# A change to a kernel

A Trainium2 kernel in Tile for eight cores. Each change is traced through the code before it is run; then its result is given, and at the end why.

## The inputs

From the reference program:

~~~python
kernel_name = 'mk_seq_postln_d2_jaxref_r8_e5665c'
~~~

The reference program's inputs, by name, type and shape, before any split over the cores:

~~~text
L0_attn_x: bfloat16 [8, 256, 128]
L0_attn_Wq: bfloat16 [128, 1024]
L0_attn_Wkv: bfloat16 [128, 512]
L0_attn_Wo: bfloat16 [1024, 128]
L0_attn_bo: bfloat16 [128]
L0_ffn_weight: bfloat16 [128, 128]
L0_ffn_bias: bfloat16 [128]
L1_attn_w_in_local: bfloat16 [384, 128]
L1_attn_b_in_local: bfloat16 [384]
L1_attn_w_out_local: bfloat16 [128, 128]
L1_attn_b_out_local: bfloat16 [128]
L1_attn_w_in_global: bfloat16 [384, 128]
L1_attn_b_in_global: bfloat16 [384]
L1_attn_w_out_global: bfloat16 [128, 128]
L1_attn_b_out_global: bfloat16 [128]
L1_ffn_Wr: bfloat16 [128, 8]
L1_ffn_br: bfloat16 [8]
L1_ffn_W1: bfloat16 [8, 128, 256]
L1_ffn_b1: bfloat16 [8, 256]
L1_ffn_W2: bfloat16 [8, 256, 128]
L1_ffn_b2: bfloat16 [8, 128]
~~~

## The kernel

This version passes the check below.

~~~python
from concourse import mybir
import concourse.bass as bass
import numpy as np
import ml_dtypes
from concourse.replica_groups import logical_to_physical_core_id, CoreAddress, get_dma_mask_from_physical
F32 = mybir.dt.float32
F16 = mybir.dt.float16
BF = mybir.dt.bfloat16
A = mybir.AluOpType
AF = mybir.ActivationFunctionType
AX = mybir.AxisListType
ET = mybir.EngineType
def input_shard_spec():
    return {"L0_attn_x": (("core_a", "core_b", "hbm"), None, None)}
def _consts():
    p = np.arange(128)
    tok = np.arange(256)
    inv = 1.0 / 10000.0 ** (np.arange(0, 64, 2, dtype=np.float32) / np.float32(64))
    ang = (tok[None, :].astype(np.float32) * inv[p % 32][:, None].astype(np.float32)).astype(np.float64)
    cs = np.concatenate([np.cos(ang), np.sin(ang)], 1)
    ident = np.eye(128)
    seg = np.zeros((128, 8))
    for t in range(2):
        for s in range(2):
            seg[s * 64:(s + 1) * 64, t * 4 + t * 2 + s] = 1.0 / 64
    onehot = np.zeros((128, 256))
    gmask = np.zeros((128, 4))
    nmask = np.zeros((128, 128))
    for h in range(4):
        gmask[h * 32:(h + 1) * 32, h] = 1.0
        nmask[h * 4:(h + 1) * 4, h * 32:(h + 1) * 32] = 1.0
        for i in range(4):
            onehot[h * 4 + i, i * 64:(i + 1) * 64] = 1.0
    e0 = np.zeros((128, 128))
    e0[0] = 1.0
    f16 = np.concatenate([ident, seg, onehot, gmask, nmask], 1).astype(np.float16)
    cmask = np.zeros((128, 2, 128))
    cmask[:, 0, :] = ((np.arange(128) // 16) % 2 == 0)[None, :]
    cmask[:, 1, :] = ((np.arange(128) // 16) % 2 == 1)[None, :]
    cen = ident - 1.0 / 128
    sel = np.zeros((128, 8))
    for e in range(8):
        sel[8 + e, e] = 1.0
        sel[8:8 + e, e] = -1.0
    bf = np.concatenate([cen, e0, cmask.reshape(128, 256), sel], 1).astype(ml_dtypes.bfloat16)
    blk = np.zeros((128, 2, 256))
    for b in range(4):
        for el in range(2):
            blk[32 * b + 2 * b + el, el] = -1e30
            blk[32 * b + 8:32 * b + 8 + 2 * b + el, el] = -1e30
    return cs.astype(np.float16), f16, bf, blk.reshape(128, 512).astype(ml_dtypes.bfloat16)
def kernel(tc, ins, outs):
    nc = tc.nc
    V, S, G, T, D = nc.vector, nc.scalar, nc.gpsimd, nc.tensor, nc.sync
    ccs, cf, cb, cblk = _consts()
    d_cs = nc.inline_tensor(ccs, "ccs")
    d_cf, d_cb, d_blk = nc.inline_tensor(cf, "cf16"), nc.inline_tensor(cb, "cbf"), nc.inline_tensor(cblk, "cblk")
    with tc.sbuf_pool(name="sb", bufs=1) as sb, tc.sbuf_pool(name="wk", bufs=2) as wk, tc.psum_pool(name="ps", bufs=2) as ps:
        def st(shape, dt, name):
            return sb.tile(shape, dt, name=name)
        def pm(name, dt=F32):
            return ps.tile([128, 512 if dt == F32 else 1024], dt, name=name, tag="m", bufs=2)
        def psS(name):
            return ps.tile([128, 1024], F32, name=name, tag="S", bufs=2)
        def psO(name):
            return ps.tile([128, 1024], F32, name=name, tag="O", bufs=1)
        x = st([128, 2, 128], BF, "x")
        wkv = st([128, 512], BF, "wkv")
        wq = st([128, 1024], BF, "wq")
        cst = st([128, 512], F16, "cst")
        kf = st([128, cf.shape[1]], F16, "kf")
        kb = st([128, cb.shape[1]], BF, "kb")
        wo = st([128, 8, 128], BF, "wo")
        wf = st([128, 128], BF, "wf")
        wl = st([128, 3, 128], BF, "wl")
        wg = st([128, 3, 128], BF, "wg")
        wol = st([128, 2, 128], BF, "wol")
        wr = st([128, 8], BF, "wr")
        w1 = st([128, 8, 256], BF, "w1")
        w2 = st([128, 8, 2, 128], BF, "w2")
        brow = st([128, 1032], BF, "brow")
        bm = st([128, 512], BF, "bm")
        b2 = st([128, 128], BF, "b2")
        bcol = st([128, 4], BF, "bcol")
        idt = st([128, 128], BF, "idt")
        warm = st([128, 512], BF, "warm")
        D.dma_start(out=x[:], in_=ins["L0_attn_x"][0].rearrange("(t p) d -> p t d", p=128))
        D.dma_start(out=wkv[:], in_=ins["L0_attn_Wkv"][:, :])
        D.dma_start(out=cst[:], in_=d_cs[:, :])
        D.dma_start(out=wq[:], in_=ins["L0_attn_Wq"][:, :])
        D.dma_start(out=wf[:], in_=ins["L0_ffn_weight"][:, :])
        D.dma_start(out=kf[:], in_=d_cf[:, :])
        D.dma_start(out=kb[:], in_=d_cb[:, :])
        D.dma_start(out=wo[:], in_=ins["L0_attn_Wo"].rearrange("(c p) d -> p c d", p=128))
        D.dma_start(out=wl[:], in_=ins["L1_attn_w_in_local"].rearrange("(c p) k -> p c k", p=128))
        S.preload_act_table_set("natural_log_exp_and_others")
        V.memset(warm[:], 0.0)
        V.memset(idt[:], 0.0)
        G.affine_select(out=idt[:], in_=idt[:], pattern=[[-1, 128]], compare_op=A.not_equal, fill=1.0, base=0, channel_multiplier=1)
        idb = idt[:]
        V.memset(brow[:], 0.0)
        V.memset(b2[:], 0.0)
        BQL, BVL, BQG, BR = 0, 256, 384, 768
        def row(lo, n, name, src=0):
            D.dma_start(out=brow[0:1, lo:lo + n], in_=ins[name][src:src + n].unsqueeze(0))
        for i, n in enumerate(("L0_attn_bo", "L0_ffn_bias", "L1_attn_b_out_local", "L1_attn_b_out_global")):
            D.dma_start(out=bcol[:, i:i + 1], in_=ins[n][:].unsqueeze(1))
        row(BQL, 128, "L1_attn_b_in_local")
        row(BQL + 128, 128, "L1_attn_b_in_local")
        row(BVL, 128, "L1_attn_b_in_local", 256)
        D.dma_start(out=wg[:], in_=ins["L1_attn_w_in_global"].rearrange("(c p) k -> p c k", p=128))
        D.dma_start(out=wol[:, 0], in_=ins["L1_attn_w_out_local"][:, :])
        D.dma_start(out=wol[:, 1], in_=ins["L1_attn_w_out_global"][:, :])
        row(BQG, 384, "L1_attn_b_in_global")
        row(BR, 8, "L1_ffn_br")
        D.dma_start(out=wr[:], in_=ins["L1_ffn_Wr"][:, :])
        D.dma_start(out=bm[:], in_=d_blk[:, :])
        D.dma_start(out=w1[:], in_=ins["L1_ffn_W1"].rearrange("e d h -> d e h"))
        for e in range(8):
            r = 34 * (e // 2) + 8 + e % 2
            D.dma_start(out=bm[r:r + 1, (e % 2) * 256:(e % 2) * 256 + 256], in_=ins["L1_ffn_b1"][e:e + 1, :])
        D.dma_start(out=b2[0:8, :], in_=ins["L1_ffn_b2"][:, :])
        D.dma_start(out=w2[:], in_=ins["L1_ffn_W2"].rearrange("e (p c) d -> p e c d", c=2))
        cs = cst[:].rearrange("p (c i) -> p c i", c=2)
        idh = kf[:, 0:128]
        segm = kf[:, 128:136]
        oneh = kf[:, 136:392]
        gmask = kf[:, 392:396]
        nmask = kf[:, 396:524]
        cen = kb[:, 0:128]
        e0 = kb[:, 128:256]
        cmask = kb[:, 256:512].rearrange("p (a f) -> p a f", a=2)
        sel = kb[:, 512:520]
        man = tc.manual_schedule(engines={ET.PE, ET.DVE, ET.Activation, ET.Pool})
        man.__enter__()
        pwm = psS("pwm")
        for i in range(6):
            T.matmul(pwm[:, 0:512], warm[:, 0:128], warm[:], start=True, stop=True)
        xT = st([128, 256], BF, "xT")
        pxT = pm("pxT", BF)
        for t in range(2):
            T.transpose(pxT[:, t * 128:(t + 1) * 128], x[:, t, :], idb)
        V.tensor_copy(xT[:], pxT[:, 0:256])
        wkr = st([128, 4, 64], BF, "wkr")
        wk4 = wkv[:, 0:256].rearrange("p (g f) -> p g f", g=4)
        V.tensor_scalar(wkr[:, :, 0:32], wk4[:, :, 32:64], -1.0, None, A.mult)
        V.tensor_copy(wkr[:, :, 32:64], wk4[:, :, 0:32])
        wqp = st([128, 2, 4, 2, 64], BF, "wqp")
        for P in range(2):
            (V if P == 0 else G).tensor_copy(wqp[:, P], wq[:, P * 512:(P + 1) * 512].rearrange("p (a m d) -> p m a d", a=2, m=4))
        kt = st([128, 2, 2, 256], F16, "kt")
        va = st([128, 2, 4, 65], F16, "va")
        vl = [st([128, 8, 17], F16, "vl%d" % t) for t in range(2)]
        vg = st([4, 129], F16, "vg")
        G.memset(va[:, :, :, 64:65], 1.0)
        for t in range(2):
            G.memset(vl[t][:, :, 16:17], 1.0)
        G.memset(vg[:, 128:129], 1.0)
        firsts = [st([128, 128], F16, "first%d" % t) for t in range(2)]
        for t in range(2):
            G.memset(firsts[t][:], 0.0)
        RMs = [st([128, 4, 32], F16, "RM%d" % t) for t in range(2)]
        qcs = {}
        def q_mm(dst, t, P):
            for m in range(4):
                T.matmul(dst[:, m * 128:(m + 1) * 128], wqp[:, P, m].rearrange("p a d -> p (a d)"), xT[:, t * 128:(t + 1) * 128], start=(m == 0), stop=(m == 3))
        def csb(t, c):
            return cs[:, c, t * 128:(t + 1) * 128].unsqueeze(1).broadcast_to([128, 4, 128])
        def q_tile(t, P):
            qcs[t, P] = st([128, 2, 4, 128], F16, "qcs%d%d" % (t, P))
        def q_direct(src, t, P, c):
            V.tensor_tensor(qcs[t, P][:, c], src.rearrange("p (m i) -> p m i", m=4), csb(t, c), A.mult)
        def q_pool(src, t, P, halves):
            q32 = wk.tile([128, 4, 128], F32, name="q32")
            S.activation(q32[:].rearrange("p m i -> p (m i)"), src, AF.Copy)
            for c in halves:
                G.tensor_tensor(qcs[t, P][:, c], q32[:], csb(t, c), A.mult)
        def k_mm(dst, P):
            T.matmul(dst[:, 0:256], wkv[:, P * 128:(P + 1) * 128], xT[:], start=True, stop=False)
            T.matmul(dst[:, 256:512], wkr[:].rearrange("p g f -> p (g f)")[:, P * 128:(P + 1) * 128], xT[:], start=False, stop=True)
        tb = {}
        def k_prod(src, P, js, eng=None):
            if P not in tb:
                tb[P] = [wk.tile([128, 2, 256], F32, name="t%d" % i) for i in range(2)]
            for ab in range(2):
                V.tensor_tensor(tb[P][ab][:, :, js], src[:, ab * 256:ab * 256 + 256][:, js].unsqueeze(1).broadcast_to([128, 2, js.stop - js.start]), cs[:, :, js], A.mult)
            (eng or V).tensor_tensor(kt[:, P, 0, js], tb[P][0][:, 0, js], tb[P][1][:, 1, js], A.add)
            (eng or V).tensor_tensor(kt[:, P, 1, js], tb[P][0][:, 1, js], tb[P][1][:, 0, js], A.subtract)
        q_tile(0, 0)
        q_tile(0, 1)
        q_tile(1, 0)
        q_tile(1, 1)
        pK0 = pm("pK0")
        k_mm(pK0, 0)
        pQ0 = pm("pQ0")
        q_mm(pQ0, 0, 0)
        pKQ = psO("pKQ")
        k_mm(pKQ[:, 0:512], 1)
        q_mm(pKQ[:, 512:1024], 0, 1)
        pv = psS("pv")
        for j in range(2):
            T.matmul(pv[:, j * 512:j * 512 + 256], xT[:, j * 128:(j + 1) * 128], wkv[:, 256:512], start=True, stop=True)
        J0, J1, JA = slice(0, 128), slice(128, 256), slice(0, 256)
        k_prod(pK0[:], 0, J0)
        q_pool(pQ0[:], 0, 0, (1,))
        q_direct(pQ0[:], 0, 0, 0)
        k_prod(pK0[:], 0, J1)
        S.activation(va[:, :, :, 0:64], pv[:].rearrange("p (j f) -> p j f", j=2)[:, :, 0:256].rearrange("p j (g f) -> p j g f", g=4), AF.Copy)
        q_pool(pKQ[:, 512:1024], 0, 1, (1,))
        q_direct(pKQ[:, 512:1024], 0, 1, 0)
        k_prod(pKQ[:, 0:512], 1, JA)
        for t in range(2):
            V.memset(RMs[t][:], 0.0)
        O = [st([128, 16, 64], F16, "O%d" % t) for t in range(2)]
        OT = [st([128, 8, 128], F16, "OT%d" % t) for t in range(2)]
        Pt, pos = {}, {}
        def s_exp(t, P, j):
            pS = psS("pS")
            qc = qcs[t, P]
            for c in range(2):
                for a in range(2):
                    T.matmul(pS[:, a * 512:(a + 1) * 512], kt[a * 64:(a + 1) * 64, P, c, j * 128:(j + 1) * 128],
                             qc[a * 64:(a + 1) * 64, c].rearrange("p m i -> p (m i)"), start=(c == 0), stop=(c == 1))
            pp = wk.tile([128, 2, 4, 128], F16, name="pp%d" % j)
            S.activation(pp[:].rearrange("p a m i -> p (a m i)"), pS[:], AF.Exp, scale=0.125, bias=-4.0)
            Pt[t, P, j] = pp
        def pvm(t, P, j):
            if j == 0:
                pos[t, P] = psO("po")
            po = pos[t, P]
            for a in range(2):
                for m in range(4):
                    o = po[:, a * 512 + m * 65:a * 512 + m * 65 + 65]
                    T.matmul(o, Pt[t, P, j][:, a, m, :], va[:, j, 2 * P + a, :], start=(m == 0 and j == 0), stop=(m == 3 and j == 1))
        def norm(t, P):
            po4 = pos[t, P][:].rearrange("p (a f) -> p a f", a=2)[:, :, 0:260].rearrange("p a (m f) -> p a m f", m=4)
            rl = wk.tile([128, 2, 4], F32, name="rl")
            V.reciprocal(rl[:], po4[:, :, :, 64])
            V.tensor_tensor(O[t][:, 8 * P:8 * P + 8].rearrange("p (a m) f -> p a m f", a=2), po4[:, :, :, 0:64], rl[:].unsqueeze(3).broadcast_to([128, 2, 4, 64]), A.mult)
        def otr(t, P, eng):
            pT = pm("pOT", F16)
            Of = O[t][:].rearrange("p h d -> p (h d)")
            for c in range(4):
                T.transpose(pT[:, c * 128:(c + 1) * 128], Of[:, (4 * P + c) * 128:(4 * P + c + 1) * 128], idh)
            d = OT[t][:, 4 * P:4 * P + 4].rearrange("p c i -> p (c i)")
            if eng is V:
                V.tensor_copy(d, pT[:, 0:512])
            else:
                S.activation(d, pT[:, 0:512], AF.Copy)
        def quant(dst, src, mag, tg):
            s4 = src.rearrange("p (b k) -> p b k", b=4)
            am = wk.tile([128, 4], F32, name="am" + tg)
            V.tensor_reduce(am[:], s4, AX.X, A.max, apply_absolute_value=True)
            ma = wk.tile([128, 4, 32], F32, name="ma" + tg)
            S.activation(ma[:].rearrange("p b k -> p (b k)"), src, AF.Abs)
            yield
            sc = wk.tile([128, 4], F32, name="sc" + tg)
            V.tensor_scalar(sc[:], am[:], 1.0 / 7.5, 1e-30, A.mult, A.max)
            yield
            rs = wk.tile([128, 4], F32, name="rs" + tg)
            V.reciprocal(rs[:], sc[:])
            yield
            rb = rs[:].unsqueeze(2).broadcast_to([128, 4, 32])
            xs = wk.tile([128, 4, 32], F32, name="xs" + tg)
            V.tensor_tensor(xs[:], s4, rb, A.mult)
            V.scalar_tensor_tensor(ma[:], ma[:], float(2.0 ** 20), rb, A.mult, A.mult)
            yield
            lo = float((1 + 2.0 ** -17) * 2.0 ** 20)
            V.scalar_tensor_tensor(xs[:], ma[:], lo, xs[:], A.max, A.add)
            yield
            V.scalar_tensor_tensor(xs[:], ma[:], lo, xs[:], A.max, A.subtract, reverse1=True)
            yield
            V.tensor_tensor(dst.rearrange("p (b k) -> p b k", b=4), xs[:], sc[:].unsqueeze(2).broadcast_to([128, 4, 32]), A.mult)
        wd = st([128, 128], F16, "wd")
        wdT = st([128, 128], F16, "wdT")
        wlT = st([128, 4, 128], BF, "wlT")
        bqm = st([128, 2, 128], BF, "bqm")
        wgT = st([128, 3, 128], BF, "wgT")
        wT2 = st([128, 2, 128], F16, "wT2")
        fbc = st([128, 128], F32, "fbc")
        def center(dst, src, n, tg):
            s1 = wk.tile([128, n], F32, name="cs" + tg)
            V.tensor_reduce(s1[:], src, AX.X, A.add)
            yield
            V.tensor_scalar(s1[:], s1[:], -1.0 / 128, None, A.mult)
            yield
            V.tensor_tensor(dst, src, s1[:].unsqueeze(2).broadcast_to([128, n, 128]), A.add)
            yield
        def prep():
            yield from quant(wd[:], wf[:], None, "w")
            pw = pm("pwd", F16)
            T.transpose(pw[:, 0:128], wd[:], idh)
            pf = pm("pfb")
            T.matmul(pf[:, 0:128], bcol[:, 1:2].broadcast_to([128, 128]), cen, start=True, stop=True)
            yield from center(wdT[:].unsqueeze(1), pw[:, 0:128].unsqueeze(1), 1, "d")
            V.tensor_copy(fbc[:], pf[:, 0:128])
            yield
            pw = pm("pwl", BF)
            for c in range(3):
                T.transpose(pw[:, c * 128:(c + 1) * 128], wl[:, c, :], idb)
            V.tensor_tensor(wlT[:, 0:2], pw[:, 0:128].unsqueeze(1).broadcast_to([128, 2, 128]), cmask, A.mult)
            V.tensor_copy(wlT[:, 2:4], pw[:, 128:384].rearrange("p (c k) -> p c k", c=2))
            G.tensor_tensor(bqm[:], brow[:, BQL:BQL + 256].rearrange("p (a f) -> p a f", a=2), cmask, A.mult)
            yield
            pw = pm("pwo", BF)
            for c in range(2):
                T.transpose(pw[:, c * 128:(c + 1) * 128], wol[:, c], idb)
            yield from center(wT2[:], pw[:, 0:256].rearrange("p (c k) -> p c k", c=2), 2, "o")
            pw = pm("pwg", BF)
            for c in range(3):
                T.transpose(pw[:, c * 128:(c + 1) * 128], wg[:, c, :], idb)
            V.tensor_copy(wgT[:], pw[:, 0:384].rearrange("p (c k) -> p c k", c=3))
            yield
        x2 = [st([128, 128], F32, "x2%d" % t) for t in range(2)]
        x2h = [st([128, 128], F16, "x2h%d" % t) for t in range(2)]
        x2T = [st([128, 128], F16, "x2T%d" % t) for t in range(2)]
        oT = [st([128, 128], F16, "oT%d" % t) for t in range(2)]
        gT = st([128, 256], F16, "gT")
        def stats(src, tg):
            sts = wk.tile([128, 6], F32, name="st" + tg)
            mv = wk.tile([128, 2], F32, name="mv" + tg)
            V.bn_stats(sts[:], src)
            yield
            V.bn_aggr(mv[:], sts[:])
            yield mv
        def rstd(var, scale, tg):
            rs = wk.tile([128, 2], F32, name="lr" + tg)
            S.activation(rs[:, 0:1], var, AF.Ln, bias=1e-5, scale=scale)
            S.activation(rs[:, 1:2], rs[:, 0:1], AF.Exp, scale=-0.5)
            return rs[:, 1:2]
        def axstd(r, y, a, b, tg):
            sqj = wk.tile([128, 128], F32, name="sq" + tg)
            ss = wk.tile([128, 1], F32, name="ss" + tg)
            V.scalar_tensor_tensor(r, y, a, b, A.mult, A.add)
            V.scalar_tensor_tensor(sqj[:], r, 1.0, r, A.mult, A.mult, accum_out=ss[:])
            return rstd(ss[:], 1.0 / 128, tg)
        def transp16(dst, src, tg, eng=None):
            pT = pm("pt" + tg, F16)
            T.transpose(pT[:, 0:128], src, idh)
            (eng or V).tensor_copy(dst, pT[:, 0:128])
        def bias_mm(dst, i, start=False, stop=False):
            T.matmul(dst, bcol[:, i:i + 1].broadcast_to([128, 128]), cen, start=start, stop=stop)
        def chain(t):
            pz = pm("pz")
            z = pz[:, 0:128]
            T.matmul(z, xT[:, t * 128:(t + 1) * 128], idb, start=True, stop=False)
            T.matmul(z, bcol[:, 0:1].broadcast_to([128, 128]), idb, start=False, stop=False)
            for c in range(8):
                T.matmul(z, OT[t][:, c], wo[:, c, :], start=False, stop=(c == 7))
            yield
            for mv in stats(z, "1"):
                yield
            zc = wk.tile([128, 128], F32, name="zc")
            V.tensor_scalar(zc[:], z, mv[:, 0:1], None, A.subtract)
            r1 = rstd(mv[:, 1:2], 1.0, "1")
            yield
            xd = wk.tile([128, 128], F16, name="xd")
            yield from quant(xd[:], zc[:], None, "x")
            x1b = wk.tile([128, 128], F32, name="x1b")
            G.tensor_scalar(x1b[:], zc[:], r1, None, A.mult)
            G.tensor_tensor(x1b[:], x1b[:], fbc[:], A.add)
            yield
            xdT = wk.tile([128, 128], F16, name="xdT")
            transp16(xdT[:], xd[:], "xd")
            yield
            py = pm("py")
            T.matmul(py[:, 0:128], xdT[:], wdT[:], start=True, stop=True)
            r = wk.tile([128, 128], F32, name="r1")
            r2 = axstd(r[:], py[:, 0:128], r1, x1b[:], "2")
            yield
            V.tensor_scalar(x2h[t][:], r[:], r2, None, A.mult)
            G.tensor_scalar(x2[t][:], r[:], r2, None, A.mult)
            yield
            transp16(x2T[t][:], x2h[t][:], "x2")
            yield
        def local(t):
            pl = pm("pl")
            for c in range(3):
                T.matmul(pl[:, c * 128:(c + 1) * 128], wlT[:, c], x2T[t][:], start=(c == 0), stop=False)
            for c in range(2):
                T.matmul(pl[:, c * 128:(c + 1) * 128], bqm[:, c], e0, start=False, stop=False)
            T.matmul(pl[:, 384:512], x2T[t][:], wlT[:, 3], start=False, stop=False)
            T.matmul(pl[:, 384:512], e0, brow[:, BVL:BVL + 128], start=False, stop=True)
            qk = wk.tile([128, 3, 128], F16, name="qk")
            V.tensor_copy(qk[:], pl[:, 0:384].rearrange("p (c i) -> p c i", c=3))
            S.activation(vl[t][:, :, 0:16], pl[:, 384:512].rearrange("p (h d) -> p h d", h=8), AF.Copy)
            yield
            pp = wk.tile([128, 4, 2, 64], F16, name="ppl")
            pa, pb = psS("pla"), psS("plb")
            for r in range(4):
                bank = (pa if r < 2 else pb)[:, (r % 2) * 512:(r % 2) * 512 + 128]
                for s in range(2):
                    T.matmul(bank[s * 64:(s + 1) * 64], qk[r * 32:(r + 1) * 32, 2, s * 64:(s + 1) * 64],
                             qk[r * 32:(r + 1) * 32, 0:2, s * 64:(s + 1) * 64], start=True, stop=True,
                             tile_position=(r * 32, s * 64))
            for i, b in enumerate((pa, pb)):
                S.activation(pp[:, 2 * i:2 * i + 2].rearrange("p r e i -> p r (e i)"), b[:].rearrange("p (r f) -> p r f", r=2)[:, :, 0:128], AF.Exp, scale=0.25, bias=-4.0)
            yield
            po = psO("plo")
            o = wk.tile([128, 8, 16], F16, name="ol")
            rl = wk.tile([128, 8], F32, name="rll")
            bs = []
            for s in range(2):
                b = po[s * 64:(s + 1) * 64, s * 512:s * 512 + 136]
                for h in range(8):
                    T.matmul(b[:, h * 17:(h + 1) * 17], pp[s * 64:(s + 1) * 64, h // 2, h % 2, :], vl[t][s * 64:(s + 1) * 64, h, :], start=(h == 0), stop=(h == 7), tile_position=(s * 64, s * 64))
                bs.append(b.rearrange("p (h f) -> p h f", h=8))
            yield
            for s in range(2):
                V.reciprocal(rl[s * 64:(s + 1) * 64], bs[s][:, :, 16])
            for s in range(2):
                V.tensor_tensor(o[s * 64:(s + 1) * 64], bs[s][:, :, 0:16], rl[s * 64:(s + 1) * 64].unsqueeze(2).broadcast_to([64, 8, 16]), A.mult)
            yield
            transp16(oT[t][:], o[:].rearrange("p h d -> p (h d)"), "ol")
            yield
        def glob():
            pg = pm("pg")
            for t in range(2):
                T.matmul(pg[:, 0:4], x2h[t][:], segm[:, t * 4:(t + 1) * 4], start=(t == 0), stop=(t == 1))
            mT = st([128, 4], F16, "mT")
            S.activation(mT[:], pg[:, 0:4], AF.Copy)
            yield
            pg = pm("pg2")
            bq = brow[:, BQG:BQG + 384]
            T.matmul(pg[:, 0:4], wgT[:, 0], mT[:], start=True, stop=False)
            T.matmul(pg[0:4, 128:256], mT[:], wgT[:, 2], start=False, stop=False)
            T.matmul(pg[0:4, 128:256], e0[:, 0:4], bq[:, 256:384], start=False, stop=False)
            T.matmul(pg[:, 0:4], bq[:, 0:128], e0[:, 0:4], start=False, stop=False)
            T.matmul(pg[:, 4:8], wgT[:, 1], mT[:], start=False, stop=False)
            T.matmul(pg[:, 4:8], bq[:, 128:256], e0[:, 0:4], start=False, stop=True)
            Qg = st([128, 4, 4], F16, "Qg")
            kg = st([128, 4], F16, "kg")
            V.tensor_tensor(Qg[:], pg[:, 0:4].unsqueeze(1).broadcast_to([128, 4, 4]), gmask.unsqueeze(2).broadcast_to([128, 4, 4]), A.mult)
            S.activation(kg[:], pg[:, 4:8], AF.Copy)
            S.activation(vg[:, 0:128], pg[0:4, 128:256], AF.Copy)
            yield
            pg = pm("pg3")
            T.matmul(pg[0:4, 0:16], kg[:], Qg[:].rearrange("p h i -> p (h i)"), start=True, stop=True)
            Pg = st([4, 16], F16, "Pg")
            S.activation(Pg[:], pg[0:4, 0:16], AF.Exp, scale=float(1 / np.sqrt(32)))
            yield
            pg = pm("pg4")
            T.matmul(pg[0:16, 0:129], Pg[:], vg[:], start=True, stop=True)
            rg = st([16, 1], F32, "rg")
            V.reciprocal(rg[:], pg[0:16, 128:129])
            og = st([16, 128], F16, "og")
            V.scalar_tensor_tensor(og[:], pg[0:16, 0:128], rg[:], nmask[0:16], A.mult, A.mult)
            yield
            pg = pm("pg5")
            T.matmul(pg[:, 0:256], og[:], oneh[0:16, :], start=True, stop=True)
            S.activation(gT[:], pg[:, 0:256], AF.Copy)
            yield
        res = [st([128, 128], BF, "res%d" % t) for t in range(2)]
        def tail(t):
            py = pm("pl1")
            y = py[:, 0:128]
            bias_mm(y, 2, start=True)
            bias_mm(y, 3)
            T.matmul(y, oT[t][:], wT2[:, 0], start=False, stop=False)
            T.matmul(y, gT[:, t * 128:(t + 1) * 128], wT2[:, 1], start=False, stop=True)
            r = wk.tile([128, 128], F32, name="r2")
            rs = axstd(r[:], y, 1.0, x2[t][:], "3")
            yield
            x3h = wk.tile([128, 128], F16, name="x3h")
            V.tensor_scalar(x3h[:], r[:], rs, None, A.mult)
            x3 = wk.tile([128, 128], F32, name="x3")
            G.tensor_scalar(x3[:], r[:], rs, None, A.mult)
            yield
            x3T = wk.tile([128, 128], F16, name="x3T")
            transp16(x3T[:], x3h[:], "x3")
            yield
            pr = pm("pr")
            lg = pr[:, 0:8]
            T.matmul(lg, e0, brow[:, BR:BR + 8], start=True, stop=False)
            T.matmul(lg, x3T[:], wr[:], start=False, stop=True)
            hb = [psS("ph") for i in range(2)]
            bank = lambda b: hb[b // 2][:, (b % 2) * 512:(b % 2) * 512 + 512]
            for b in range(4):
                for k in range(4):
                    e, c = 2 * b + k // 2, k % 2
                    w1v = w1[:, e].rearrange("p (q c) -> p c q", c=2)[:, c]
                    T.matmul(bank(b)[:, k * 128:(k + 1) * 128], w1v, x3T[:], start=(k == 0), stop=False)
            nm = wk.tile([128, 1], F32, name="nm")
            mx = wk.tile([128, 1], F32, name="mx")
            V.tensor_reduce(mx[:], lg, AX.X, A.max)
            V.tensor_reduce(nm[:], lg, AX.X, A.max, negate=True)
            yield
            RM = RMs[t]
            lgb = lg.unsqueeze(1).broadcast_to([128, 4, 8])
            V.tensor_scalar(RM[:, :, 0:8], lgb, mx[:], None, A.is_lt)
            V.tensor_scalar(RM[:, :, 8:16], lgb, mx[:], None, A.is_ge)
            ex = wk.tile([128, 8], F32, name="ex")
            sm = wk.tile([128, 1], F32, name="sm")
            S.activation(ex[:], lg, AF.Exp, bias=nm[:], accum_out=sm[:])
            yield
            R = wk.tile([128, 128], F16, name="R")
            transp16(R[:], RM[:].rearrange("p g e -> p (g e)"), "R")
            yield
            for k in range(4):
                for b in range(4):
                    bmv = bm[32 * b:32 * b + 32, (k // 2) * 256:(k // 2) * 256 + 256].rearrange("p (q c) -> p c q", c=2)[:, k % 2]
                    T.matmul(bank(b)[:, k * 128:(k + 1) * 128], bmv, R[32 * b:32 * b + 32, :], start=False, stop=(k == 3))
            mp = wk.tile([128, 1], F32, name="mp")
            V.reciprocal(mp[:], sm[:])
            pf = pm("pfirst")
            T.matmul(pf[0:8, 0:128], sel, R[:], start=True, stop=True)
            h = wk.tile([128, 4, 4, 128], F16, name="h")
            for b in range(4):
                d = h[:, b].rearrange("p k i -> p (k i)")
                if b % 2 == 0:
                    S.activation(d, bank(b), AF.Relu)
                else:
                    V.tensor_scalar(d, bank(b), 0.0, None, A.max)
            yield
            F = firsts[t]
            S.activation(F[0:8, :], pf[0:8, 0:128], AF.Relu)
            py = pm("pmy")
            y = py[:, 0:128]
            for b in range(4):
                for k in range(4):
                    T.matmul(y, h[:, b, k], w2[:, 2 * b + k // 2, k % 2, :], start=(b == 0 and k == 0), stop=False)
            T.matmul(y, F[:], b2[:], start=False, stop=True)
            r = wk.tile([128, 128], F32, name="r3")
            V.scalar_tensor_tensor(r[:], y, mp[:], x3[:], A.mult, A.add)
            yield
            for mv in stats(r[:], "4"):
                yield
            rs = rstd(mv[:, 1:2], 1.0, "4")
            yield
            V.tensor_scalar(res[t][:], r[:], mv[:, 0:1], rs, A.subtract, A.mult)
            yield
        def run(*gens):
            live = list(gens)
            while live:
                for g in list(live):
                    try:
                        next(g)
                    except StopIteration:
                        live.remove(g)
        s_exp(0, 0, 0)
        pq0 = pm("pq")
        q_mm(pq0, 1, 0)
        s_exp(0, 0, 1)
        q_pool(pq0[:], 1, 0, (0, 1))
        man.__exit__(None, None, None)
        pq1 = pm("pq")
        q_mm(pq1, 1, 1)
        q_pool(pq1[:], 1, 1, (0, 1))
        with tc.high_priority(-500):
            run(prep())
        s_exp(0, 1, 0)
        s_exp(0, 1, 1)
        pvm(0, 0, 0)
        pvm(0, 0, 1)
        norm(0, 0)
        s_exp(1, 0, 0)
        s_exp(1, 0, 1)
        pvm(0, 1, 0)
        pvm(0, 1, 1)
        norm(0, 1)
        otr(0, 0, V)
        otr(0, 1, V)
        s_exp(1, 1, 0)
        s_exp(1, 1, 1)
        pvm(1, 0, 0)
        pvm(1, 0, 1)
        norm(1, 0)
        pvm(1, 1, 0)
        pvm(1, 1, 1)
        norm(1, 1)
        otr(1, 0, S)
        otr(1, 1, S)
        run(chain(1))
        run(chain(0))
        run(local(1), glob())
        run(local(0))
        run(tail(1), tail(0))
        every = [st([128, 8, 128], BF, "every%d" % t) for t in range(2)]
        outv = outs[0].rearrange("r (t p) d -> p r t d", p=128)
        def info(a, b):
            sp, dp = logical_to_physical_core_id(a, 0), logical_to_physical_core_id(b, 0)
            pe = CoreAddress.from_physical(dp)
            return pe.pnc, pe.rid, get_dma_mask_from_physical(sp, dp)
        with tc.collective(replica_groups=[list(range(8))], shared_outs=[e[:] for e in every], sems=2) as cc:
            for arm in tc.SwitchCoreId([ET.Pool, ET.SP], n=128):
                r = arm.logical % 8
                base = arm.logical - r
                if r == 0:
                    cc.wait_entry_barrier(synchronizes=[])
                for t in range(2):
                    if r != 0:
                        pnc, rid, mask = info(arm.logical, base)
                        cc.remote_dma(every[t][:, r, :], res[t][:], remote_sem=cc.sems[t], pid=pnc, routing_id=rid, dma_engine_mask=mask)
                    else:
                        tot = sum(bin(info(base + k, base)[2]).count("1") for k in range(1, 8))
                        D.dma_start(out=outv[:, 0, t], in_=res[t][:])
                        cc.wait_inc(cc.sems[t], tot, acquire=[every[t][:]])
                        D.dma_start(out=outv[:, 1:8, t], in_=every[t][:, 1:8])
~~~

## The check

Each version is built for the chip and then run in the instruction-level simulator with its race detector on. The run must end, and the outputs must be finite and agree with the reference within bounds. A version can fail by a data race, a semaphore race, a deadlock, NaN or inf, wrong values, a read of memory that it has not written, or a refusal by the build. The simulator fills memory that was never written with NaN and refuses most reads of bytes that still belong to an earlier tile. Tile gives a tile its slot at its first write; tiles of one tag take their slots in the order in which the code first writes them, while other ready work may be reordered; a deadlock over slots is found when the kernel is built.

## Change 1, to the kernel above

~~~diff
--- before.py
+++ after.py
@@ -58,12 +58,12 @@
     with tc.sbuf_pool(name="sb", bufs=1) as sb, tc.sbuf_pool(name="wk", bufs=2) as wk, tc.psum_pool(name="ps", bufs=2) as ps:
         def st(shape, dt, name):
             return sb.tile(shape, dt, name=name)
-        def pm(name, dt=F32):
-            return ps.tile([128, 512 if dt == F32 else 1024], dt, name=name, tag="m", bufs=2)
+        def pm(name):
+            return ps.tile([128, 512], F32, name=name, tag="a", bufs=3)
+        def pt(name, dt=F16):
+            return ps.tile([128, 256 if dt == F32 else 512], dt, name=name, tag="t", bufs=2)
         def psS(name):
             return ps.tile([128, 1024], F32, name=name, tag="S", bufs=2)
-        def psO(name):
-            return ps.tile([128, 1024], F32, name=name, tag="O", bufs=1)
         x = st([128, 2, 128], BF, "x")
         wkv = st([128, 512], BF, "wkv")
         wq = st([128, 1024], BF, "wq")
@@ -134,10 +134,10 @@
         man = tc.manual_schedule(engines={ET.PE, ET.DVE, ET.Activation, ET.Pool})
         man.__enter__()
         pwm = psS("pwm")
-        for i in range(6):
+        for i in range(4):
             T.matmul(pwm[:, 0:512], warm[:, 0:128], warm[:], start=True, stop=True)
         xT = st([128, 256], BF, "xT")
-        pxT = pm("pxT", BF)
+        pxT = pt("pxT", BF)
         for t in range(2):
             T.transpose(pxT[:, t * 128:(t + 1) * 128], x[:, t, :], idb)
         V.tensor_copy(xT[:], pxT[:, 0:256])
@@ -179,36 +179,37 @@
             T.matmul(dst[:, 0:256], wkv[:, P * 128:(P + 1) * 128], xT[:], start=True, stop=False)
             T.matmul(dst[:, 256:512], wkr[:].rearrange("p g f -> p (g f)")[:, P * 128:(P + 1) * 128], xT[:], start=False, stop=True)
         tb = {}
+        last = [None]
         def k_prod(src, P, js, eng=None):
             if P not in tb:
                 tb[P] = [wk.tile([128, 2, 256], F32, name="t%d" % i) for i in range(2)]
             for ab in range(2):
                 V.tensor_tensor(tb[P][ab][:, :, js], src[:, ab * 256:ab * 256 + 256][:, js].unsqueeze(1).broadcast_to([128, 2, js.stop - js.start]), cs[:, :, js], A.mult)
             (eng or V).tensor_tensor(kt[:, P, 0, js], tb[P][0][:, 0, js], tb[P][1][:, 1, js], A.add)
-            (eng or V).tensor_tensor(kt[:, P, 1, js], tb[P][0][:, 1, js], tb[P][1][:, 0, js], A.subtract)
+            last[0] = (eng or V).tensor_tensor(kt[:, P, 1, js], tb[P][0][:, 1, js], tb[P][1][:, 0, js], A.subtract)
         q_tile(0, 0)
         q_tile(0, 1)
         q_tile(1, 0)
         q_tile(1, 1)
-        pK0 = pm("pK0")
+        pS0 = psS("pKQ0")
+        pK0, pQ0 = pS0[:, 0:512], pS0[:, 512:1024]
         k_mm(pK0, 0)
-        pQ0 = pm("pQ0")
         q_mm(pQ0, 0, 0)
-        pKQ = psO("pKQ")
-        k_mm(pKQ[:, 0:512], 1)
-        q_mm(pKQ[:, 512:1024], 0, 1)
+        pK1, pQ1 = pm("pK1"), pm("pQ1")
+        k_mm(pK1, 1)
+        q_mm(pQ1, 0, 1)
         pv = psS("pv")
         for j in range(2):
             T.matmul(pv[:, j * 512:j * 512 + 256], xT[:, j * 128:(j + 1) * 128], wkv[:, 256:512], start=True, stop=True)
         J0, J1, JA = slice(0, 128), slice(128, 256), slice(0, 256)
-        k_prod(pK0[:], 0, J0)
-        q_pool(pQ0[:], 0, 0, (1,))
-        q_direct(pQ0[:], 0, 0, 0)
-        k_prod(pK0[:], 0, J1)
+        k_prod(pK0, 0, J0)
+        q_pool(pQ0, 0, 0, (1,))
+        q_direct(pQ0, 0, 0, 0)
+        k_prod(pK0, 0, J1)
         S.activation(va[:, :, :, 0:64], pv[:].rearrange("p (j f) -> p j f", j=2)[:, :, 0:256].rearrange("p j (g f) -> p j g f", g=4), AF.Copy)
-        q_pool(pKQ[:, 512:1024], 0, 1, (1,))
-        q_direct(pKQ[:, 512:1024], 0, 1, 0)
-        k_prod(pKQ[:, 0:512], 1, JA)
+        q_pool(pQ1[:], 0, 1, (1,))
+        q_direct(pQ1[:], 0, 1, 0)
+        k_prod(pK1[:], 1, JA)
         for t in range(2):
             V.memset(RMs[t][:], 0.0)
         O = [st([128, 16, 64], F16, "O%d" % t) for t in range(2)]
@@ -226,19 +227,18 @@
             Pt[t, P, j] = pp
         def pvm(t, P, j):
             if j == 0:
-                pos[t, P] = psO("po")
-            po = pos[t, P]
+                pos[t, P] = [pm("po%d" % a) for a in range(2)]
             for a in range(2):
                 for m in range(4):
-                    o = po[:, a * 512 + m * 65:a * 512 + m * 65 + 65]
-                    T.matmul(o, Pt[t, P, j][:, a, m, :], va[:, j, 2 * P + a, :], start=(m == 0 and j == 0), stop=(m == 3 and j == 1))
+                    T.matmul(pos[t, P][a][:, m * 65:m * 65 + 65], Pt[t, P, j][:, a, m, :], va[:, j, 2 * P + a, :], start=(m == 0 and j == 0), stop=(m == 3 and j == 1))
         def norm(t, P):
-            po4 = pos[t, P][:].rearrange("p (a f) -> p a f", a=2)[:, :, 0:260].rearrange("p a (m f) -> p a m f", m=4)
-            rl = wk.tile([128, 2, 4], F32, name="rl")
-            V.reciprocal(rl[:], po4[:, :, :, 64])
-            V.tensor_tensor(O[t][:, 8 * P:8 * P + 8].rearrange("p (a m) f -> p a m f", a=2), po4[:, :, :, 0:64], rl[:].unsqueeze(3).broadcast_to([128, 2, 4, 64]), A.mult)
+            for a in range(2):
+                po4 = pos[t, P][a][:, 0:260].rearrange("p (m f) -> p m f", m=4)
+                rl = wk.tile([128, 4], F32, name="rl")
+                V.reciprocal(rl[:], po4[:, :, 64])
+                V.tensor_tensor(O[t][:, 8 * P + 4 * a:8 * P + 4 * a + 4], po4[:, :, 0:64], rl[:].unsqueeze(2).broadcast_to([128, 4, 64]), A.mult)
         def otr(t, P, eng):
-            pT = pm("pOT", F16)
+            pT = pt("pOT")
             Of = O[t][:].rearrange("p h d -> p (h d)")
             for c in range(4):
                 T.transpose(pT[:, c * 128:(c + 1) * 128], Of[:, (4 * P + c) * 128:(4 * P + c + 1) * 128], idh)
@@ -288,25 +288,25 @@
             yield
         def prep():
             yield from quant(wd[:], wf[:], None, "w")
-            pw = pm("pwd", F16)
+            pw = pt("pwd")
             T.transpose(pw[:, 0:128], wd[:], idh)
-            pf = pm("pfb")
+            pf = pt("pfb", F32)
             T.matmul(pf[:, 0:128], bcol[:, 1:2].broadcast_to([128, 128]), cen, start=True, stop=True)
             yield from center(wdT[:].unsqueeze(1), pw[:, 0:128].unsqueeze(1), 1, "d")
             V.tensor_copy(fbc[:], pf[:, 0:128])
             yield
-            pw = pm("pwl", BF)
+            pw = pt("pwl", BF)
             for c in range(3):
                 T.transpose(pw[:, c * 128:(c + 1) * 128], wl[:, c, :], idb)
             V.tensor_tensor(wlT[:, 0:2], pw[:, 0:128].unsqueeze(1).broadcast_to([128, 2, 128]), cmask, A.mult)
             V.tensor_copy(wlT[:, 2:4], pw[:, 128:384].rearrange("p (c k) -> p c k", c=2))
             G.tensor_tensor(bqm[:], brow[:, BQL:BQL + 256].rearrange("p (a f) -> p a f", a=2), cmask, A.mult)
             yield
-            pw = pm("pwo", BF)
+            pw = pt("pwo", BF)
             for c in range(2):
                 T.transpose(pw[:, c * 128:(c + 1) * 128], wol[:, c], idb)
             yield from center(wT2[:], pw[:, 0:256].rearrange("p (c k) -> p c k", c=2), 2, "o")
-            pw = pm("pwg", BF)
+            pw = pt("pwg", BF)
             for c in range(3):
                 T.transpose(pw[:, c * 128:(c + 1) * 128], wg[:, c, :], idb)
             V.tensor_copy(wgT[:], pw[:, 0:384].rearrange("p (c k) -> p c k", c=3))
@@ -335,7 +335,7 @@
             V.scalar_tensor_tensor(sqj[:], r, 1.0, r, A.mult, A.mult, accum_out=ss[:])
             return rstd(ss[:], 1.0 / 128, tg)
         def transp16(dst, src, tg, eng=None):
-            pT = pm("pt" + tg, F16)
+            pT = pt("pt" + tg)
             T.transpose(pT[:, 0:128], src, idh)
             (eng or V).tensor_copy(dst, pT[:, 0:128])
         def bias_mm(dst, i, start=False, stop=False):
@@ -363,7 +363,7 @@
             xdT = wk.tile([128, 128], F16, name="xdT")
             transp16(xdT[:], xd[:], "xd")
             yield
-            py = pm("py")
+            py = pt("py", F32)
             T.matmul(py[:, 0:128], xdT[:], wdT[:], start=True, stop=True)
             r = wk.tile([128, 128], F32, name="r1")
             r2 = axstd(r[:], py[:, 0:128], r1, x1b[:], "2")
@@ -396,12 +396,11 @@
             for i, b in enumerate((pa, pb)):
                 S.activation(pp[:, 2 * i:2 * i + 2].rearrange("p r e i -> p r (e i)"), b[:].rearrange("p (r f) -> p r f", r=2)[:, :, 0:128], AF.Exp, scale=0.25, bias=-4.0)
             yield
-            po = psO("plo")
             o = wk.tile([128, 8, 16], F16, name="ol")
             rl = wk.tile([128, 8], F32, name="rll")
             bs = []
             for s in range(2):
-                b = po[s * 64:(s + 1) * 64, s * 512:s * 512 + 136]
+                b = pm("plo%d" % s)[s * 64:(s + 1) * 64, 0:136]
                 for h in range(8):
                     T.matmul(b[:, h * 17:(h + 1) * 17], pp[s * 64:(s + 1) * 64, h // 2, h % 2, :], vl[t][s * 64:(s + 1) * 64, h, :], start=(h == 0), stop=(h == 7), tile_position=(s * 64, s * 64))
                 bs.append(b.rearrange("p (h f) -> p h f", h=8))
@@ -434,19 +433,19 @@
             S.activation(kg[:], pg[:, 4:8], AF.Copy)
             S.activation(vg[:, 0:128], pg[0:4, 128:256], AF.Copy)
             yield
-            pg = pm("pg3")
+            pg = pt("pg3", F32)
             T.matmul(pg[0:4, 0:16], kg[:], Qg[:].rearrange("p h i -> p (h i)"), start=True, stop=True)
             Pg = st([4, 16], F16, "Pg")
             S.activation(Pg[:], pg[0:4, 0:16], AF.Exp, scale=float(1 / np.sqrt(32)))
             yield
-            pg = pm("pg4")
+            pg = pt("pg4", F32)
             T.matmul(pg[0:16, 0:129], Pg[:], vg[:], start=True, stop=True)
             rg = st([16, 1], F32, "rg")
             V.reciprocal(rg[:], pg[0:16, 128:129])
             og = st([16, 128], F16, "og")
             V.scalar_tensor_tensor(og[:], pg[0:16, 0:128], rg[:], nmask[0:16], A.mult, A.mult)
             yield
-            pg = pm("pg5")
+            pg = pt("pg5", F32)
             T.matmul(pg[:, 0:256], og[:], oneh[0:16, :], start=True, stop=True)
             S.activation(gT[:], pg[:, 0:256], AF.Copy)
             yield
@@ -502,7 +501,7 @@
                     T.matmul(bank(b)[:, k * 128:(k + 1) * 128], bmv, R[32 * b:32 * b + 32, :], start=False, stop=(k == 3))
             mp = wk.tile([128, 1], F32, name="mp")
             V.reciprocal(mp[:], sm[:])
-            pf = pm("pfirst")
+            pf = pt("pfirst", F32)
             T.matmul(pf[0:8, 0:128], sel, R[:], start=True, stop=True)
             h = wk.tile([128, 4, 4, 128], F16, name="h")
             for b in range(4):
@@ -546,7 +545,7 @@
         pq1 = pm("pq")
         q_mm(pq1, 1, 1)
         q_pool(pq1[:], 1, 1, (0, 1))
-        with tc.high_priority(-500):
+        with tc.issue_after(last[0].ins), tc.high_priority(-400):
             run(prep())
         s_exp(0, 1, 0)
         s_exp(0, 1, 1)
@@ -570,11 +569,11 @@
         norm(1, 1)
         otr(1, 0, S)
         otr(1, 1, S)
+        run(chain(0))
         run(chain(1))
-        run(chain(0))
         run(local(1), glob())
         run(local(0))
-        run(tail(1), tail(0))
+        run(tail(0), tail(1))
         every = [st([128, 8, 128], BF, "every%d" % t) for t in range(2)]
         outv = outs[0].rearrange("r (t p) d -> p r t d", p=128)
         def info(a, b):
~~~

### Trace

1. The hunks in order:
- Pools: `pm` becomes tag "a" with 3 slots of [128, 512] F32. New `pt` has tag "t", 2 slots of 1 KiB per partition. `psO` (tag "O") is removed.
- Warm-up goes from 6 matmuls to 4, and `pxT` moves to "t".
- `last` keeps the final `k_prod` subtract. `pK0` and `pQ0` become halves of one "S" tile, and `pK1` and `pQ1` become "a" tiles.
- `pvm` and `norm` use two "a" tiles per (t, P). `otr` uses "t".
- `prep`, `transp16`, the `py` of `chain`, `pg3` to `pg5` and `pfirst` move to "t". `plo` becomes two "a" tiles.
- `prep` runs under `tc.issue_after(last[0].ins)` and priority -400. `chain` and `tail` run core 0's tile index first.

2. PSUM space. Before: "m" 2 × 2 KiB, "S" 2 × 4 KiB, "O" 1 × 4 KiB, in all 4096 + 8192 + 4096 = 16384 bytes. After: "a" 3 × 2048 = 6144, "t" 2 × 1024 = 2048, "S" 8192, in all 16384 bytes. That is exactly the 16 KiB per partition in the Trainium skill's "PSUM — Partial Sum Buffer". The question is whether each "t" slot is rounded up to its own 2 KiB bank; then the sum would be 18432 bytes, nine banks, and the build would refuse. If only the storage of the tag is rounded, two slots fill one bank. The printed lines do not contain the allocator, so this stays the largest open risk. The shape `256 if dt == F32 else 512` makes every "t" tile exactly half a bank, as a layout with two slots to a bank needs.

3. If two "t" slots share a bank, can a `start=True` in one break a sum in the other? The same skill page says a first matmul clears the bits of the whole bank but not its data. The F32 users of "t" are `pfb`, `py` in `chain`, `pg3`, `pg4`, `pg5` and `pfirst`. Each is one matmul with `start=True, stop=True`. The others are transposes of 2-byte elements, which never accumulate. The sums over several matmuls (`pz`, `pl`, `pg`, `pg2`, `pl1`, `pr`, `pmy`, `po0`, `po1`, and `pS` and `ph`) use `pm` or `psS`, whose tiles fill whole banks. No open sum lives in "t", so cleared bits cost nothing.

4. A shared bank also raises the collision of a TensorE write with a VectorE read, for example `pfb` written while `center` reads `pwd`. The kernel states no semaphores here; Tile orders accesses of different engines by bank within one tile, and `pfb` and `pwd` are two tiles. Nothing printed bypasses that tracking, as these accesses are in no critical section. This leaves a smaller residual risk than the space question.

5. Sizes in "t". `otr` writes 4 × 128 = 512 F16, the full tile. `pwl` and `pwg` write 384, `pxT` and `pwo` 256. In F32, `pg5` writes 256, `pg4` reaches column 129, and the rest stay at 128 or below. Every access fits.

6. "S" at the start. First writes: `pwm`, `pKQ0`, `pv`, then the `pS` tiles. `pv` takes the slot of `pwm`, which has no reader. The first two `pS` tiles follow the readers of `pKQ0` and the copy of `pv` into `va`. `k_mm(pK0, 0)` fills columns 0 to 511 of its tile and `q_mm(pQ0, 0, 0)` columns 512 to 1023, so each group keeps its own bank. In the manual section the reads `k_prod(pK0, 0, J0)`, `q_pool(pQ0, ...)`, `q_direct` and `k_prod(pK0, 0, J1)` all stand before `s_exp(0, 0, 0)`. No cycle forms.

7. "a" at the start. `pK1`, `pQ1` and `pq0` take the three slots. `pq1` needs one released by the earlier `q_direct` or `k_prod`. Next come `po0` and `po1` for (0,0), then pairs for (0,1), (1,0) and (1,1). At most one pair must be live before its `norm`, and each `norm` precedes the next `pvm` pair in code. Two of three slots suffice.

8. Indices in `pvm` and `norm`. For a = 1, m = 3 the output is columns 195 to 259, inside 512. `norm` takes 0:260 as 4 × 65, column 64 being the row sum. For P = 1, a = 1 it writes `O[t][:, 12:16]`, the heads that the old `(a m)` view gave. `rl` is now [128, 4] with 2 buffers, written and used once per a. The values are unchanged.

9. `issue_after`. Every call of `k_prod` leaves `eng` as None, so `last[0]` holds VectorE's final subtract from `k_prod(pK1[:], 1, JA)`. It is traced before `prep`, so VectorE instructions of `prep` go behind an earlier instruction that depends on nothing in `prep`. `xT` and `wkr`, which feed it, come from outside `prep` as well. The edge cannot close a loop.

10. "t" through `prep` and `otr`. `pwd` and `pfb` are live together, two slots. `pwl` and `pwo` need the releases of `pwd` after `center` and of `pfb` after the `fbc` copy; neither read needs a later "t" tile. `pOT` comes behind `prep` in tag order, and `prep` needs nothing from attention. This may delay `otr`, but does not block it.

11. `local(1)` beside `glob()`. "a" order is `pl`, `pg`, `pg2`, `plo0`, `plo1`. The last two need the slots of `pl` and `pg`, read by the `qk` and `vl` copies and the `mT` copy. `plo0` uses partitions 0 to 63 and `plo1` 64 to 127, each read only there: `b` ends at column 136 and all 8 × 17 columns are written. Row tiles 0 and 64 write different banks. The "t" tiles `pg3` to `pg5` form a chain with one reader set each.

12. The two tails. "a" order is `pl1` twice, `pr` twice, `pmy` twice. "t" order is `ptx3` twice, `ptR` twice, `pfirst` twice. The second tail's `ph` pair waits for both "S" slots of tail 0. Tail 0's relus need only R(0), bias matmuls and its own `ph`. R(1) needs `lg` in `pr`, not `ph`, so the "t" order does not wait on "S". No cycle appears.

13. Order swap. `chain(0)` reads `OT[0]`, written by `otr(0, 0, V)` and `otr(0, 1, V)`; `chain(1)` reads `OT[1]`, filled before it. `local(1)` and `glob` read `x2T` and `x2h` after both chains. The collective still reads `res[0]` and `res[1]` after both tails.

14. Weighing: no data, order or slot fault follows from the traced lines. The riskiest new access is a TensorE write into one half-bank "t" slot beside a VectorE read of the other; single-matmul groups close the accumulation side. A refusal for nine banks remains the main way to fail. With 16384 bytes by the declared shapes, the forecast is that the version will pass, with moderate confidence.

Verdict before the run: it passes the check (chance of passing: 60 in 100).

### Result

The version was refused by the build.

~~~text
ValueError: Not enough space for pool "ps" with 18 kb per partition, max_allocated=0 in MemoryType.PSUM. There was 8 banks left
Pool allocated at kernel.py:65
~~~

## Trying a fix

Step 2 named this fault: each 1 KiB "t" slot of pool "ps" takes a whole bank, so 3 + 2 + 4 banks give the message's 18 kb against 8 banks. One bank must go; "a" can spare it, since its users need at most two live tiles.

~~~diff
--- before.py
+++ after.py
@@ -60,5 +60,5 @@
             return sb.tile(shape, dt, name=name)
         def pm(name):
-            return ps.tile([128, 512], F32, name=name, tag="a", bufs=3)
+            return ps.tile([128, 512], F32, name=name, tag="a", bufs=2)
         def pt(name, dt=F16):
             return ps.tile([128, 256 if dt == F32 else 512], dt, name=name, tag="t", bufs=2)
~~~

Banks now total 2 for "a", 2 for "t" and 4 for "S", exactly 8. The new risk is a slot deadlock in "a". `pq0` follows the readers of `pQ1`; each `po0`, `po1` pair is normalized before the next; `plo0` and `plo1` follow the readers of `pg` and `pg2`; `pmy` follows those of `pr`. No cycle appears. A second fault hidden by the refusal, perhaps around `issue_after`, remains possible but less likely. Chance of passing: 85 in 100.

The patched version passed the check.

The run confirms that with "a" at two slots the tiles fit and no slot deadlock arises; the patched version was not run on a chip. The patch cures the fault for the check. It gives up the third "a" slot: `q_mm(pq0, 1, 0)` now waits for the readers of `pQ1`. The separate "t" tag stays. Another place to mend is `bufs=2` of `pt` set to 1, untested, where `pfb` would wait for `pwd`.

## Why change 1 failed

Tile pads every PSUM slot to a whole bank of 2 KiB, so a tile declared at half a bank saves nothing. The rule comes from Tile's allocator, and the total that the build asked for bears it out. The limit it meets is the chip's own, the banks per partition of the Trainium skill's "PSUM — Partial Sum Buffer". Before the change the same pool fitted exactly: "m" took 2 banks, "S" 4 and "O" 2, each with full-bank shapes, so padding had nothing to add.

On a chip. The build refuses this version, so no program exists and nothing reaches a chip.

The trace in hindsight. Step 2 went wrong. It asked the right question, even worked out "18432 bytes, nine banks", then left it open and fell back on the declared bytes. It took `256 if dt == F32 else 512` as a sign that two slots share a bank, which the padding rule excludes.

The earlier `pm` was a hint, though not proof: it used `512 if dt == F32 else 1024`, a full bank even for small transposes.

Steps 3 and 4 then examined bits and collisions in a shared bank that this allocation never creates, and step 14 ranked that access as the riskiest new one. Step 14 did name a refusal for nine banks as the main way to fail, but it still forecast a pass. Step 5's sizes are right but do not bear on the space.

Step 1 also misnamed the swap: `run(chain(0))` moved ahead concerns token tile 0, not a core. The trace named no second fault beyond the space question, and the patched version showed none in the check.

To carry over. When a change splits PSUM into new tags or narrows a tile below 2 KiB, add up whole banks per slot over all tags (each slot rounded up, times `bufs`) and compare with 8, since a half-bank shape saves nothing.
